# A change to a kernel

A Trainium2 kernel in raw Bass. Each change is traced through the code before it is run; then its result is given, and at the end why.

## The inputs

From the reference program:

~~~python
kernel_name = 'mk_prb_d1_jaxref_r4_515a58'
~~~

The reference program's inputs, by name, type and shape:

~~~text
L0_attn_hidden_states: float32 [1, 2048, 512]
L0_attn_w_qkv: float32 [1536, 512]
L0_attn_w_o: float32 [512, 512]
L0_ffn_gate_W_packed: int32 [4096, 256]
L0_ffn_gate_scales: float32 [4096, 16]
L0_ffn_up_W_packed: int32 [4096, 256]
L0_ffn_up_scales: float32 [4096, 16]
L0_ffn_down_W_packed: int32 [512, 2048]
L0_ffn_down_scales: float32 [512, 128]
~~~

## The kernel

This version passes the check below. Parts that the changes do not touch are left out, as marked.

~~~python
import numpy as np
import concourse.bass as bass
from concourse import mybir
from contextlib import ExitStack
F32 = mybir.dt.float32
F32R = mybir.dt.float32r
BF16 = mybir.dt.bfloat16
F16 = mybir.dt.float16
I32 = mybir.dt.int32
ALU = mybir.AluOpType
ACT = mybir.ActivationFunctionType
AX = mybir.AxisListType
P = 128
S = 2048
H = 512
NH = 16
D = H // NH
MLP = 4096
KT = H // P
TT = S // P
W = 512
TC = S // W
EPS = 1e-5
MASKED = -float(2 ** 100)
NO_MAX = -3.0e38
SCALE = 1.0 / float(np.sqrt(np.float32(D)))
# ... lines 27 to 30 left out
def norm_and_project(nc, x, wqkv_t, qk_scratch, v_scratch, xn_lo_scratch, xn_hi, xn_lo):
    LOADS = 4
    PER = TT // LOADS
    UNITS_QK = 2 * KT * TC
    UNITS = UNITS_QK + TT
    SLOTS = 4
    with ExitStack() as ctx:
        def sb(name, shape, dt):
            return ctx.enter_context(nc.sbuf_tensor(name, shape, dt))
        def sem(name):
            return ctx.enter_context(nc.semaphore(name))
# ... lines 42 to 54 left out
        pt = ctx.enter_context(nc.psum_tensor("pt", [P, 2, W], F32))
        pj = ctx.enter_context(nc.psum_tensor("pj", [P, SLOTS, W], F32))
        x_loaded = [sem(f"x_loaded{i}") for i in range(LOADS)]
# ... lines 58 to 69 left out
        projected = sem("projected")
        hi_made = sem("hi_made")
        lo_made = sem("lo_made")
        stored = [sem(f"stored{i}") for i in range(SLOTS)]
        stored_v = [sem(f"stored_v{i}") for i in range(2)]
        block = ctx.enter_context(nc.Block())
        @block.sync
        def _(sp):
            for i in range(LOADS):
                sp.dma_start(x_sb[:, i * PER:(i + 1) * PER, :],
                             x[i * PER * P:(i + 1) * PER * P, :].rearrange("(t p) h -> p t h", p=P)
                             ).then_inc(x_loaded[i], 16)
                if i < 3:
                    sp.dma_start(w_sb[:, :, i * H:(i + 1) * H],
                                 wqkv_t[:, i * H:(i + 1) * H].rearrange("(k p) o -> p k o", p=P)
                                 ).then_inc(w_loaded[i], 16)
            sp.wait_ge(xn_lo_made, TT)
            sp.dma_start(xn_lo_scratch, xn_lo[:, :, :].bitcast(F32)).then_inc(xn_lo_stored, 16)
            for u in range(UNITS):
                sp.wait_ge(hi_made, u + 1)
                sp.wait_ge(lo_made, u + 1)
                if u < UNITS_QK:
                    ot, tc = divmod(u, TC)
                    rows = slice((ot % KT) * P, (ot % KT + 1) * P)
                    for part, tile in ((0, out_hi), (1, out_lo)):
                        sp.dma_start(qk_scratch[ot // KT, part, rows, tc * W:(tc + 1) * W],
                                     tile[:, u % SLOTS, :].bitcast(F32)).then_inc(stored[u % SLOTS], 16)
                else:
                    tt = u - UNITS_QK
                    sp.dma_start(v_scratch[tt * P:(tt + 1) * P, :, :],
                                 out_v[:, tt % 2, :, :, :].rearrange("p h a d -> p h (a d)").bitcast(F32)
                                 ).then_inc(stored_v[tt % 2], 16)
            sp.wait_ge(xn_lo_stored, 16)
            for s in range(SLOTS):
                sp.wait_ge(stored[s], 32 * (UNITS_QK // SLOTS))
            for s in range(2):
                sp.wait_ge(stored_v[s], 16 * (TT // 2))
        @block.gpsimd
        def _(pool):
            nc.gpsimd.memset(ident[:, :], 0.0).then_inc(ident_made, 1)
            pool.wait_ge(ident_made, 1)
            nc.gpsimd.affine_select(out=ident[:, :], in_=ident[:, :], compare_op=ALU.not_equal, fill=1.0,
                                    base=0, pattern=[[-1, P]], channel_multiplier=1).then_inc(ident_made, 1)
        @block.scalar
        def _(act):
            for i in range(LOADS):
                act.wait_ge(stats_made, (2 * PER + 1) * (i + 1))
                cols = slice(i * PER, (i + 1) * PER)
                nc.scalar.activation(std[:, cols], var_eps[:, cols], ACT.Sqrt).then_inc(std_made, 1)
            for i in range(3):
                act.wait_ge(w_loaded[i], 16)
                nc.scalar.activation(w_hi[:, :, i * H:(i + 1) * H], w_sb[:, :, i * H:(i + 1) * H],
                                     ACT.Copy).then_inc(w_hi_made, 1)
            for tt in range(TT):
                act.wait_ge(transposed, tt + 1)
                nc.scalar.activation(xn_hi[:, :, tt * P:(tt + 1) * P],
                                     pt[:, tt % 2, :].rearrange("p (k t) -> p k t", k=KT),
                                     ACT.Copy).then_inc(xn_hi_made, 1)
            for u in range(UNITS):
                act.wait_ge(projected, u + 1)
                if u < UNITS_QK:
                    if u >= SLOTS:
                        act.wait_ge(stored[u % SLOTS], 32 * (u // SLOTS))
                    nc.scalar.activation(out_hi[:, u % SLOTS, :], pj[:, u % SLOTS, :],
                                         ACT.Copy).then_inc(hi_made, 1)
                else:
                    tt = u - UNITS_QK
                    if tt >= 2:
                        act.wait_ge(stored_v[tt % 2], 16 * (tt // 2))
                    nc.scalar.activation(out_v[:, tt % 2, :, 0, :],
                                         pj[:, u % SLOTS, :].rearrange("p (h d) -> p h d", h=NH),
                                         ACT.Copy).then_inc(hi_made, 1)
# ... lines 142 to 187 left out
        def _(pe):
            pe.wait_ge(ident_made, 2)
            for tt in range(TT):
                pe.wait_ge(xn_made, tt + 1)
                if tt >= 2:
                    pe.wait_ge(xn_lo_made, tt - 1)
                for kt in range(KT):
                    par, half = divmod(kt, 2)
                    first = 2 * P * half + par
                    last = nc.tensor.transpose(pt[:, tt % 2, kt * P:(kt + 1) * P],
                                               x_sb[:, tt, first:first + 2 * P - 1:2], ident[:, :])
                last.then_inc(transposed, 1)
            pe.wait_ge(xn_lo_made, TT)
            for u in range(UNITS):
                if u % (KT * TC) == 0:
                    pe.wait_ge(w_lo_made, u // (KT * TC) + 1)
                if u >= SLOTS:
                    pe.wait_ge(lo_made, u - SLOTS + 1)
                for kt in range(KT):
                    if u < UNITS_QK:
                        ot, tc = divmod(u, TC)
                        o, t = slice(ot * P, (ot + 1) * P), slice(tc * W, (tc + 1) * W)
                        last = mm3(nc, pj[:, u % SLOTS, :], w_hi[:, kt, o], w_lo[:, kt, o],
                                   xn_hi[:, kt, t], xn_lo[:, kt, t], kt == 0, kt == KT - 1)
                    else:
                        tt = u - UNITS_QK
                        o, t = slice(2 * H, 3 * H), slice(tt * P, (tt + 1) * P)
                        last = mm3(nc, pj[:, u % SLOTS, :], xn_hi[:, kt, t], xn_lo[:, kt, t],
                                   w_hi[:, kt, o], w_lo[:, kt, o], kt == 0, kt == KT - 1)
                last.then_inc(projected, 1)
def attention(nc, qk_scratch, v_scratch, sum_scratch, attn_t):
    GROUP = 4
    ROWS = 3 * D
    VW = 3 * D
    CAP = W
    QK_BUFS = GROUP
    V_BUFS = 2
    E_BUFS = 4
    LO_LEAD = 1
    HI_LEAD = 2
    LEAD = 3
    UNITS = [(i, k, min(CAP, P * (i + 1) - k)) for i in range(TT) for k in range(0, P * (i + 1), CAP)]
    NU = len(UNITS)
    STEPS = [(qc, pair, 0 if pair < 2 * qc + 1 else W // 2) for qc in range(TC) for pair in range(2 * qc + 2)]
    NS = len(STEPS)
    WHOLE = {8, 13, 17}
    POOL_HI = set(range(NS))
    POOL_LO = {3, 6, 11, 16}
    LAST = [s for s in range(NS) if s + 1 == NS or STEPS[s + 1][0] != STEPS[s][0]]
    CHAIN = 3 * NS // 4
    BESIDE = {s: [] for s in range(NS)}
    for u in range(NU):
        ahead, s = divmod(CHAIN + u * NS // NU, NS)
        BESIDE[s].append((2 - ahead, u))
    HI = [None if s in WHOLE else "pool" if s in POOL_HI else "act" for s in range(NS)]
    LO = [None if s in WHOLE else "pool" if s in POOL_LO else "dve" for s in range(NS)]
    CREDIT = 4
    def made(parts, who, h, s):
        whole, part = divmod(s, NS)
        return (h + whole) * parts.count(who) + parts[:part + 1].count(who) + CREDIT
    with ExitStack() as ctx:
        def sb(name, shape, dt):
            return ctx.enter_context(nc.sbuf_tensor(name, shape, dt))
        def sem(name):
            return ctx.enter_context(nc.semaphore(name))
        q_stack = [sb(f"q_stack{i}", [P, S], F32R) for i in range(QK_BUFS)]
        k_stack = [sb(f"k_stack{i}", [P, S], F32R) for i in range(QK_BUFS)]
        v_stack = [sb(f"v_stack{i}", [P, TT, VW], F32R) for i in range(V_BUFS)]
        e_sb = sb("e_sb", [P, E_BUFS, 2, W], F32)
        e_hi = sb("e_hi", [P, E_BUFS, 2, W], F32R)
        e_lo = sb("e_lo", [P, E_BUFS, 2, W], F32R)
        lo_sum = sb("lo_sum", [D + 1, 2, W], F32)
        max_part = sb("max_part", [P, TT, TC], F32)
        row_max = sb("row_max", [P, TT], F32)
        rest1 = sb("rest1", [P, TT], F32)
        rest2 = sb("rest2", [P, TT], F32)
# ... lines 264 to 267 left out
        p_st = ctx.enter_context(nc.psum_tensor("p_st", [P, 2, 2, W], F32))
        p_s = ctx.enter_context(nc.psum_tensor("p_s", [P, 2, W], F32))
        p_o = ctx.enter_context(nc.psum_tensor("p_o", [P, 2, W], F32))
# ... lines 271 to 285 left out
        pv_done = sem("pv_done")
        lo_sum_made = sem("lo_sum_made")
        o_free = sem("o_free")
        sums_out = [sem(f"sums_out{i}") for i in range(2)]
        block = ctx.enter_context(nc.Block())
        NC = 6
        def load_qk(sp, h, par):
            rows = bass.ds(h * D, D)
            for strip, part in enumerate((0, 0, 1)):
                sp.dma_start(q_stack[par][strip * D:(strip + 1) * D, :].bitcast(F32),
                             qk_scratch[0, part, rows, :]).then_inc(qk_loaded[par], 16)
            for strip, part in enumerate((0, 1, 0)):
                sp.dma_start(k_stack[par][strip * D:(strip + 1) * D, :].bitcast(F32),
                             qk_scratch[1, part, rows, :]).then_inc(qk_loaded[par], 16)
        def load_v(sp, h, par):
            for part, col in ((0, 2 * D), (1, 0)):
                sp.dma_start(v_stack[par][:, :, col:col + D].bitcast(F32),
                             v_scratch[:, bass.ds(2 * h + part, 1), :].rearrange("(t p) a d -> p t (a d)", p=P)
                             ).then_inc(v_loaded[par], 16)
        @block.sync
        def _(sp):
            load_qk(sp, 0, 0)
            load_v(sp, 0, 0)
            for h in range(1, QK_BUFS - 1):
                load_qk(sp, h, h)
            def group(g, last):
                for j in range(GROUP):
                    h = g * GROUP + j
                    sp.wait_ge(pv_done, h * NS + E_BUFS)
                    if not (last and j + 1 >= GROUP):
                        load_v(sp, h + 1, (j + 1) % V_BUFS)
                    if not (last and j + QK_BUFS - 1 >= GROUP):
                        load_qk(sp, h + QK_BUFS - 1, (j + QK_BUFS - 1) % QK_BUFS)
                    for qc in range(TC):
                        sp.wait_ge(lo_sum_made, h * TC + qc + 1)
                        sp.dma_start(sum_scratch[bass.ds(h, 1), qc * W:(qc + 1) * W],
                                     lo_sum[D:D + 1, qc % 2, :]).then_inc(sums_out[qc % 2], 16)
            sp.sem_inc(sums_out[0], 16)
            sp.sem_inc(sums_out[1], 16)
            with sp.Fori(0, NH // GROUP - 1) as g:
                group(g, False)
            group(NH // GROUP - 1, True)
            for s in sums_out:
                sp.wait_ge(s, 16 * (NH * TC // 2 + 1))
        def ahead(g, j, s, steps, last):
            dj, s = divmod(s + steps, NS)
            if last and j + dj >= GROUP:
                return None
            return g * GROUP + j + dj, (j + dj) % GROUP, s
        def make_hi(eng, h, s):
# ... lines 336 to 341 left out
            else:
                eng.sem_inc(pool_turns, 1)
                nc.gpsimd.tensor_scalar(e_hi[:, s % E_BUFS, :, 0:w], e_sb[:, s % E_BUFS, :, 0:w], 1.0, 1.0, ALU.mult,
                                        ALU.mult).then_inc(hi_made["pool"], 1)
        def make_lo(eng, h, s):
            who, w = LO[s], W - STEPS[s][2]
# ... lines 348 to 353 left out
        def _(pool):
            nc.gpsimd.memset(ident[:, :], 0.0).then_inc(consts, 1)
            nc.gpsimd.memset(mask_q[:, :], 0.0).then_inc(consts, 1)
            nc.gpsimd.memset(mask_k[:, 0:P], MASKED).then_inc(consts, 1)
            nc.gpsimd.memset(mask_k[:, P:], 0.0).then_inc(consts, 1)
            nc.gpsimd.memset(max_cols[:, :, :], 0.0).then_inc(consts, 1)
            nc.gpsimd.memset(max_part[:, :, :], NO_MAX).then_inc(consts, 1)
            pool.wait_ge(consts, NC)
            nc.gpsimd.affine_select(out=ident[:, :], in_=ident[:, :], compare_op=ALU.not_equal, fill=1.0,
                                    base=0, pattern=[[-1, P]], channel_multiplier=1).then_inc(consts, 1)
            nc.gpsimd.affine_select(out=mask_q[:, :], in_=mask_q[:, :], compare_op=ALU.is_ge, fill=MASKED,
                                    base=0, pattern=[[-1, P]], channel_multiplier=1).then_inc(consts, 1)
            nc.gpsimd.affine_select(out=mask_k[:, P:], in_=mask_k[:, P:], compare_op=ALU.is_ge, fill=MASKED,
                                    base=0, pattern=[[1, P]], channel_multiplier=-1).then_inc(consts, 1)
            pool.wait_ge(consts, NC + 3)
            pool.sem_inc(hi_made["pool"], CREDIT)
            pool.sem_inc(lo_made["pool"], CREDIT)
            def hi(h, s):
                if HI[s] == "pool":
                    make_hi(pool, h, s)
            def lo(h, s):
                if LO[s] == "pool":
                    make_lo(pool, h, s)
            def group(g, last):
                for j in range(GROUP):
                    for s in range(NS):
                        if (at := ahead(g, j, s, HI_LEAD, last)) is not None:
                            hi(at[0], at[2])
                        if (at := ahead(g, j, s, LO_LEAD, last)) is not None:
                            lo(at[0], at[2])
            for s in range(HI_LEAD):
                hi(0, s)
            for s in range(LO_LEAD):
                lo(0, s)
            with pool.Fori(0, NH // GROUP - 1) as g:
                group(g, False)
            group(NH // GROUP - 1, True)
# ... lines 391 to 421 left out
            def group(g, last):
                for j in range(GROUP):
                    h = g * GROUP + j
                    final = last and j == GROUP - 1
                    for s in range(NS):
                        if (at := ahead(g, j, s, LEAD - 1, last)) is not None and HI[at[2]] == "act":
                            make_hi(act, at[0], at[2])
                        if (at := ahead(g, j, s, LEAD, last)) is not None:
                            exps(at[0], at[2])
                        if s >= NS - TC and not final:
                            max_row(h + 1, (j + 1) % QK_BUFS, s - (NS - TC))
                        if s - 1 in LAST:
                            lower_part(h, s - 1)
                    lower_part(h, NS - 1)
# ... lines 436 to 439 left out
        def _(dve):
# ... lines 441 to 457 left out
            def split_max(h, first=False):
# ... lines 459 to 473 left out
                nc.vector.tensor_copy(max_cols[:, :, ROWS + 2], rest2[:, :]).then_inc(max_split, 1)
            def add_parts(g, h, j, qc):
                dve.wait_ge(lo_sum_made, h * TC + qc + 1)
                nc.vector.tensor_tensor(attn_t[j * D:(j + 1) * D, bass.ds(g * S + qc * W, W)],
                                        p_o[2 * D:VW, qc % 2, :], lo_sum[0:D, qc % 2, :],
                                        ALU.add).then_inc(o_free, 1)
            for u in range(NU):
                unit_max(0, u)
# ... lines 482 to 485 left out
            for s in range(LO_LEAD):
                if LO[s] == "dve":
                    make_lo(dve, 0, s)
            def group(g, last):
                for j in range(GROUP):
                    h = g * GROUP + j
                    for s in range(NS):
                        if s == CHAIN and not (last and j + 1 >= GROUP):
                            split_max(h + 1)
                        if (at := ahead(g, j, s, LO_LEAD, last)) is not None and LO[at[2]] == "dve":
                            make_lo(dve, at[0], at[2])
                        for heads, u in BESIDE[s]:
                            if not (last and j + heads >= GROUP):
                                unit_max(h + heads, u)
                        if s - 1 in LAST:
                            add_parts(g, h, j, STEPS[s - 1][0])
                    add_parts(g, h, j, TC - 1)
            with dve.Fori(0, NH // GROUP - 1) as g:
                group(g, False)
            group(NH // GROUP - 1, True)
        @block.tensor
# ... lines 507 to 585 left out
            def group(g, last):
                for j in range(GROUP):
                    h = g * GROUP + j
                    pe.wait_ge(v_loaded[j % V_BUFS], (g * (GROUP // V_BUFS) + j // V_BUFS + 1) * 32)
                    for s in range(NS):
                        if (at := ahead(g, j, s, LEAD, last)) is not None:
                            scores_t(*at)
                        for heads, u in BESIDE[s]:
                            if last and j + heads >= GROUP:
                                continue
                            par = (j + heads) % QK_BUFS
                            if u == 0:
                                pe.wait_ge(qk_loaded[par], (g + (j + heads) // QK_BUFS + 1) * 96)
                            scores(h + heads, par, u)
                        if s >= NS - TC and not (last and j + 1 >= GROUP):
                            turn_max(h + 1, s - (NS - TC))
                        product_v(h, j % V_BUFS, s)
            with pe.Fori(0, NH // GROUP - 1) as g:
                group(g, False)
            group(NH // GROUP - 1, True)
def output_projection(nc, x_t, wo_t, sum_scratch, rsum_scratch, xn_lo_scratch, xn_lo, acc):
    SUMS = NH * S // P
    with ExitStack() as ctx:
        def sb(name, shape, dt):
            return ctx.enter_context(nc.sbuf_tensor(name, shape, dt))
        def sem(name):
            return ctx.enter_context(nc.semaphore(name))
        sums = sb("sums", [P, SUMS], F32)
        rsums = sb("rsums", [P, SUMS], F32)
        wo_sb = sb("wo_sb", [P, KT, H], F32)
        rows = sb("rsum_rows", [P, NH // 4, S], F32)
        xt_sb = sb("xt_sb", [P, KT, S], F32)
        po = ctx.enter_context(nc.psum_tensor("po", [P, 2, KT, W], F32))
        loaded = sem("sums_loaded")
        wo_loaded = sem("wo_loaded")
        x_loaded = sem("xt_loaded")
        xn_lo_loaded = sem("xn_lo_loaded")
        inverted = sem("inverted")
        stored = sem("rsums_stored")
        rows_loaded = [sem(f"rows_loaded{g}") for g in range(NH // 4)]
        normalised = sem("normalised")
        projected = sem("o_projected")
        added = sem("o_added")
        block = ctx.enter_context(nc.Block())
        @block.sync
        def _(sp):
            sp.dma_start(sums[:, :], sum_scratch.rearrange("h (a b) -> (h a) b", b=SUMS)).then_inc(loaded, 16)
            sp.dma_start(wo_sb[:, :, :], wo_t.rearrange("(k p) o -> p k o", p=P)).then_inc(wo_loaded, 16)
            sp.dma_start(xt_sb[:, :, :], x_t.rearrange("(k p) t -> p k t", p=P)).then_inc(x_loaded, 16)
            sp.dma_start(xn_lo[:, :, :].bitcast(F32), xn_lo_scratch).then_inc(xn_lo_loaded, 16)
            sp.wait_ge(inverted, 1)
            sp.dma_start(rsum_scratch.rearrange("h (a b) -> (h a) b", b=SUMS), rsums[:, :]).then_inc(stored, 16)
            sp.wait_ge(stored, 16)
            for g in range(NH // 4):
                for j in range(4):
                    sp.dma_start(rows[j * D:(j + 1) * D, g, :],
                                 rsum_scratch[4 * g + j, :].partition_broadcast(D)).then_inc(rows_loaded[g], 16)
            sp.wait_ge(xn_lo_loaded, 16)
        @block.vector
        def _(dve):
            dve.wait_ge(loaded, 16)
            nc.vector.reciprocal(rsums[:, :], sums[:, :]).then_inc(inverted, 1)
            for g in range(NH // 4):
                dve.wait_ge(rows_loaded[g], 64)
                cols = slice(g * S, (g + 1) * S)
                nc.vector.tensor_tensor(acc[:, cols], acc[:, cols], rows[:, g, :],
                                        ALU.mult).then_inc(normalised, 1)
            dve.wait_ge(x_loaded, 16)
            for tc in range(TC):
                dve.wait_ge(projected, tc + 1)
                t = slice(tc * W, (tc + 1) * W)
                nc.vector.tensor_tensor(acc[:, :].rearrange("p (k t) -> p k t", k=KT)[:, :, t], xt_sb[:, :, t],
                                        po[:, tc % 2, :, :], ALU.add).then_inc(added, 1)
        @block.tensor
        def _(pe):
            pe.wait_ge(wo_loaded, 16)
            pe.wait_ge(normalised, NH // 4)
            for tc in range(TC):
                if tc >= 2:
                    pe.wait_ge(added, tc - 1)
                for ot in range(KT):
                    for g in range(NH // 4):
                        last = nc.tensor.matmul(po[:, tc % 2, ot, :], wo_sb[:, g, ot * P:(ot + 1) * P],
                                                acc[:, g * S + tc * W:g * S + (tc + 1) * W],
                                                start=g == 0, stop=g == NH // 4 - 1)
                last.then_inc(projected, 1)
def feed_forward(nc, gate_p, up_p, gate_up_s, down_p, down_s, xn_hi, xn_lo, acc, out_t):
    CN = 2 * P
    CHUNKS = MLP // CN
    PAIR = 2
    ROUND = PAIR * TC
    NB = 8
    REP = P // NB
    GELU_A = 0.044715
    GELU_B = 0.7978845608028654
    CODE_SCALE = float(2 ** 14)
    with ExitStack() as ctx:
        acc = acc[:, :].rearrange("p (k t) -> p k t", k=KT)
        def sb(name, shape, dt):
            return ctx.enter_context(nc.sbuf_tensor(name, shape, dt))
        def sem(name):
            return ctx.enter_context(nc.semaphore(name))
        packed = [sb(f"packed{i}", [P, 3, W], I32) for i in range(2)]
        scales = [sb(f"scales{i}", [P, 3, W], F32) for i in range(2)]
        high = sb("high", [P, W], I32)
        pair = sb("pair", [P, W], I32)
        magnitude = sb("magnitude", [P, W], I32)
# ... lines 693 to 695 left out
        gate = sb("gate", [P, 2, W], F32)
        poly = sb("poly", [P, 2, W], F32)
        inter = sb("inter", [P, 2, W], F32)
        i_hi = sb("i_hi", [P, 2, 2, W], F32R)
        i_lo = sb("i_lo", [P, 2, 2, W], F32R)
        p_gate = ctx.enter_context(nc.psum_tensor("p_gate", [P, 2, W], F32))
        p_up = ctx.enter_context(nc.psum_tensor("p_up", [P, 2, W], F32))
        p_out = ctx.enter_context(nc.psum_tensor("p_out", [P, KT, W], F32))
        loaded = [sem(f"ffn_loaded{i}") for i in range(2)]
        unpacked = sem("unpacked")
        weight_hi = sem("weight_hi")
        weight_lo = sem("weight_lo")
# ... lines 708 to 718 left out
        added = sem("added")
        out_stored = sem("out_stored")
        block = ctx.enter_context(nc.Block())
        def load_chunk(sp, c, par):
            cols = bass.ds(c * CN, CN)
            for m, pk in enumerate((gate_p, up_p)):
                sp.dma_start(packed[par][:, m, :].rearrange("p (k n) -> p k n", k=2),
                             pk[:, cols].rearrange("(k p) n -> p k n", p=P)).then_inc(loaded[par], 16)
            sp.dma_start(packed[par][:, 2, :], down_p[bass.ds(c * P, P), :]).then_inc(loaded[par], 16)
            for b in range(NB):
                rows = slice(b * REP, (b + 1) * REP)
                sp.dma_start(scales[par][rows, 0:2, :].rearrange("p m (k n) -> p m k n", k=2),
                             gate_up_s[:, :, b, cols].partition_broadcast(REP)).then_inc(loaded[par], 16)
                sp.dma_start(scales[par][rows, 2, :], down_s[bass.ds(c * NB + b, 1), :].rearrange("a h -> (a h)")
                             .partition_broadcast(REP)).then_inc(loaded[par], 16)
        LOADED = 16 * (3 + 2 * NB)
        @block.sync
        def _(sp):
            load_chunk(sp, 0, 0)
            load_chunk(sp, 1, 1)
            def round_(i, last):
                for half in range(PAIR):
                    c = PAIR * i + half
                    if not last:
                        sp.wait_ge(weight_lo, 3 * (c + 1))
                        load_chunk(sp, c + 2, half)
            with sp.Fori(0, CHUNKS // PAIR - 1) as i:
                round_(i, False)
            for tc in range(TC):
                sp.wait_ge(added, (CHUNKS - 1) * TC + tc + 2)
                sp.dma_start(out_t[:, tc * W:(tc + 1) * W].rearrange("(k p) t -> p k t", p=P),
                             acc[:, :, tc * W:(tc + 1) * W]).then_inc(out_stored, 16)
            sp.wait_ge(out_stored, 16 * TC)
        def steps(eng, body):
            with eng.Fori(0, CHUNKS // PAIR - 1) as i:
                for j in range(ROUND):
                    body(i, j, False, j % TC == 3)
            for j in range(ROUND):
                body(CHUNKS // PAIR - 1, j, j == ROUND - 1, j % TC == 3 or j >= TC)
# ... lines 758 to 760 left out
        def _(act):
            def hi_weights(c, par, m, first=False):
                act.wait_ge(unpacked, 7 * (3 * c + m + 1))
                if not first:
                    act.wait_ge(*((up_done, (c - 1) * TC + 1) if m < 2 else (down_done, (c - 1) * TC + 2)))
                nc.scalar.activation(w_hi[par][:, m, :, :], weight[:, :, :], ACT.Copy,
                                     scale=CODE_SCALE).then_inc(weight_hi, 1)
            def elementwise(n, buf):
                act.wait_ge(gate_done, n + 1)
                act.wait_ge(gelu_done, n + 1)
                nc.scalar.activation(gate[:, :, :], p_gate[:, :, :], ACT.Copy).then_inc(gate_out, 1)
                nc.scalar.activation(poly[:, :, :], p_gate[:, :, :], ACT.Square).then_inc(gate_out, 1)
                act.wait_ge(poly_done, 2 * n + 2)
                act.wait_ge(i_lo_done, n + 1)
                nc.scalar.activation(inter[:, :, :], poly[:, :, :], ACT.Tanh, scale=GELU_B).then_inc(tanh_done, 1)
                act.wait_ge(inter_done, n + 2)
                act.wait_ge(down_done, n + 1)
                nc.scalar.activation(i_hi[:, buf, :, :], inter[:, :, :], ACT.Copy).then_inc(i_hi_done, 1)
            def body(i, j, final, no_weights):
                if not no_weights:
                    c, par, _ = next_chunk(i, j)
                    hi_weights(c, par, j % TC)
                if not final:
                    elementwise(ROUND * i + j + 1, (j + 1) % 2)
            act.sem_inc(gate_out, 2)
            for m in range(3):
                hi_weights(0, 0, m, first=True)
            elementwise(0, 0)
            steps(act, body)
        @block.gpsimd
        def _(pool):
            def elementwise(n):
                pool.wait_ge(gate_out, 2 * n + 4)
                pool.sem_inc(pool_turns, 1)
                nc.gpsimd.tensor_scalar(poly[:, :, :], poly[:, :, :], GELU_A, 1.0, ALU.mult,
                                        ALU.add).then_inc(poly_done, 1)
                pool.wait_ge(poly_done, 2 * n + 1)
                nc.gpsimd.tensor_tensor(poly[:, :, :], poly[:, :, :], gate[:, :, :], ALU.mult).then_inc(poly_done, 1)
            def body(i, j, final, no_weights):
                if not final:
                    elementwise(ROUND * i + j + 1)
            elementwise(0)
            steps(pool, body)
        @block.vector
        def _(dve):
            def unpack(c, par, m, loads, first=False):
                k = 3 * c + m
                pk = packed[par][:, m, :]
                def own(step):
                    dve.wait_ge(unpacked, 7 * k + step)
                dve.wait_ge(loaded[par], LOADED * loads)
                if not (first and m == 0):
                    own(0)
                    dve.wait_ge(weight_lo, k)
                nc.vector.tensor_scalar(high[:, :], pk, 0xF0, 12, ALU.bitwise_and,
                                        ALU.logical_shift_left).then_inc(unpacked, 1)
                nc.vector.tensor_scalar(pair[:, :], pk, 0x0F, None, ALU.bitwise_and).then_inc(unpacked, 1)
                own(2)
                nc.vector.tensor_tensor(pair[:, :], pair[:, :], high[:, :], ALU.bitwise_or).then_inc(unpacked, 1)
                own(3)
                nc.vector.tensor_scalar(magnitude[:, :], pair[:, :], 0x00070007, 9, ALU.bitwise_and,
                                        ALU.logical_shift_left).then_inc(unpacked, 1)
                nc.vector.tensor_scalar(high[:, :], pair[:, :], 0x00080008, 12, ALU.bitwise_and,
                                        ALU.logical_shift_left).then_inc(unpacked, 1)
                own(5)
                nc.vector.tensor_tensor(magnitude[:, :], magnitude[:, :], high[:, :],
                                        ALU.bitwise_or).then_inc(unpacked, 1)
                own(6)
                codes = magnitude[:, :].bitcast(F16).rearrange("p (n a) -> p a n", a=2)
                sc = scales[par][:, m, :].unsqueeze(1).broadcast_to([P, 2, W])
                nc.vector.tensor_tensor(weight[:, :, :], codes, sc, ALU.mult).then_inc(unpacked, 1)
            def lo_weights(c, par, m):
                dve.wait_ge(weight_hi, 3 * c + m + 1)
                nc.vector.scalar_tensor_tensor(w_lo[par][:, m, :, :], weight[:, :, :], CODE_SCALE,
                                               w_hi[par][:, m, :, :].bitcast(F32), ALU.mult,
                                               ALU.subtract).then_inc(weight_lo, 1)
            def elementwise(n, buf):
                dve.wait_ge(tanh_done, n + 1)
                nc.vector.scalar_tensor_tensor(inter[:, :, :], inter[:, :, :], 1.0, gate[:, :, :],
                                               ALU.add, ALU.mult).then_inc(gelu_done, 1)
                dve.wait_ge(gelu_done, n + 2)
                dve.wait_ge(up_done, n + 2)
                nc.vector.scalar_tensor_tensor(inter[:, :, :], inter[:, :, :], 0.5, p_up[:, :, :],
                                               ALU.mult, ALU.mult).then_inc(inter_done, 1)
                dve.wait_ge(i_hi_done, n + 1)
                nc.vector.tensor_tensor(i_lo[:, buf, :, :], inter[:, :, :], i_hi[:, buf, :, :].bitcast(F32),
                                        ALU.subtract).then_inc(i_lo_done, 1)
            def body(i, j, final, no_weights):
# ... lines 849 to 856 left out
                here = acc[:, :, (j % TC) * W:(j % TC + 1) * W]
                nc.vector.tensor_tensor(here, here, p_out[:, :, :], ALU.add).then_inc(added, 1)
            dve.sem_inc(gelu_done, 1)
            dve.sem_inc(i_lo_done, 1)
            dve.sem_inc(inter_done, 1)
            dve.sem_inc(added, 1)
            for m in range(3):
                unpack(0, 0, m, 1, first=True)
                lo_weights(0, 0, m)
            elementwise(0, 0)
            steps(dve, body)
        @block.tensor
        def _(pe):
            def gate_and_up(i, j, n):
                par = j // TC % 2
                tokens = slice((j % TC) * W, (j % TC + 1) * W)
                for m, bank, free, done in ((0, p_gate, gate_out, gate_done), (1, p_up, inter_done, up_done)):
                    if j % TC == 0:
                        pe.wait_ge(weight_lo, 3 * (PAIR * i + j // TC) + m + 1)
                    pe.wait_ge(free, 2 * n + 2 if m == 0 else n + 1)
                    for nt in range(2):
                        for kt in range(KT):
# ... lines 879 to 883 left out
            def down(i, j, n):
# ... lines 885 to 887 left out
                pe.wait_ge(i_lo_done, n + 2)
                pe.wait_ge(added, n + 1)
                for ot in range(KT):
                    for nt in range(2):
# ... lines 892 to 900 left out
                down(i, j, n)
            pe.sem_inc(up_done, 1)
            pe.sem_inc(down_done, 2)
            gate_and_up(0, 0, 0)
            steps(pe, body)
def layer(nc, x, x_t, wqkv_t, wo_t, gate_p, up_p, gate_up_s, down_p, down_s, out_t):
    qk_scratch = nc.dram_tensor("qk_scratch", (2, 2, H, S), F32).ap()
    v_scratch = nc.dram_tensor("v_scratch", (S, 2 * NH, D), F32).ap()
    sum_scratch = nc.dram_tensor("sum_scratch", (NH, S), F32).ap()
    rsum_scratch = nc.dram_tensor("rsum_scratch", (NH, S), F32).ap()
    xn_lo_scratch = nc.dram_tensor("xn_lo_scratch", (P, KT, S), F32).ap()
    with nc.sbuf_tensor("xn_hi", [P, KT, S], F32R) as xn_hi:
        with nc.sbuf_tensor("xn_lo_made", [P, KT, S], F32R) as xn_lo:
            norm_and_project(nc, x, wqkv_t, qk_scratch, v_scratch, xn_lo_scratch, xn_hi, xn_lo)
        with nc.sbuf_tensor("acc", [P, KT * S], F32) as acc:
            attention(nc, qk_scratch, v_scratch, sum_scratch, acc)
            with nc.sbuf_tensor("xn_lo", [P, KT, S], F32R) as xn_lo:
                output_projection(nc, x_t, wo_t, sum_scratch, rsum_scratch, xn_lo_scratch, xn_lo, acc)
                feed_forward(nc, gate_p, up_p, gate_up_s, down_p, down_s, xn_hi, xn_lo, acc, out_t)
def kernel(**inputs):
    import numpy as _np
    import concourse.bacc as _bacc
# ... lines 923 to 933 left out
        "gate_p": by_tiles(a["ffn_gate_W_packed"]),
        "up_p": by_tiles(a["ffn_up_W_packed"]),
        "gate_up_s": _np.stack([by_tiles(a["ffn_gate_scales"]), by_tiles(a["ffn_up_scales"])])
# ... lines 937 to 942 left out
    for name, v in laid.items():
        v = _np.ascontiguousarray(v)
        arrays[f"in_{name}"] = v
        args.append(nc.dram_tensor(f"in_{name}", v.shape, _mybir.dt.from_np(v.dtype), kind="ExternalInput").ap())
    args.append(nc.dram_tensor("out_t", (H, S), _mybir.dt.float32, kind="ExternalOutput").ap())
# ... lines 948 to 951 left out
~~~

## The check

Each version is built for the chip and then run in the instruction-level simulator with its race detector on. The run must end, and the outputs must be finite and agree with the reference within bounds. A version can fail by a data race, a semaphore race, a deadlock, NaN or inf, wrong values, a read of memory that it has not written, or a refusal by the build. The simulator fills memory that was never written with NaN and refuses most reads of bytes that still belong to an earlier tile.

## Change 1, to the kernel above

~~~diff
--- before.py
+++ after.py
@@ -215,7 +215,7 @@
                         last = mm3(nc, pj[:, u % SLOTS, :], xn_hi[:, kt, t], xn_lo[:, kt, t],
                                    w_hi[:, kt, o], w_lo[:, kt, o], kt == 0, kt == KT - 1)
                 last.then_inc(projected, 1)
-def attention(nc, qk_scratch, v_scratch, sum_scratch, attn_t):
+def attention(nc, qk_scratch, v_scratch, sum_scratch, wo_t, wo_sb, attn_t):
     GROUP = 4
     ROWS = 3 * D
     VW = 3 * D
@@ -241,6 +241,12 @@
         BESIDE[s].append((2 - ahead, u))
     HI = [None if s in WHOLE else "pool" if s in POOL_HI else "act" for s in range(NS)]
     LO = [None if s in WHOLE else "pool" if s in POOL_LO else "dve" for s in range(NS)]
+    NORMALISE = [[] for s in range(NS)]
+    for n in range((NH // GROUP - 1) * TC):
+        NORMALISE[2 + n].append((n // TC, n % TC))
+    for qc in range(TC - 1):
+        NORMALISE[LAST[qc] + 4].append((NH // GROUP - 1, qc))
+    ORDER = [piece for pieces in NORMALISE for piece in pieces] + [(NH // GROUP - 1, TC - 1)]
     CREDIT = 4
     def made(parts, who, h, s):
         whole, part = divmod(s, NS)
@@ -257,6 +263,7 @@
         e_hi = sb("e_hi", [P, E_BUFS, 2, W], F32R)
         e_lo = sb("e_lo", [P, E_BUFS, 2, W], F32R)
         lo_sum = sb("lo_sum", [D + 1, 2, W], F32)
+        recip = sb("recip", [P, W], F32)
         max_part = sb("max_part", [P, TT, TC], F32)
         row_max = sb("row_max", [P, TT], F32)
         rest1 = sb("rest1", [P, TT], F32)
@@ -286,6 +293,11 @@
         pv_done = sem("pv_done")
         lo_sum_made = sem("lo_sum_made")
         o_free = sem("o_free")
+        rows_loaded = [sem(f"rows_loaded{g}") for g in range(NH // GROUP)]
+        last_rows = [sem(f"last_rows{qc}") for qc in range(TC)]
+        inverted = sem("inverted")
+        normalised = sem("normalised")
+        wo_loaded = sem("wo_loaded")
         sums_out = [sem(f"sums_out{i}") for i in range(2)]
         block = ctx.enter_context(nc.Block())
         NC = 6
@@ -297,6 +309,10 @@
             for strip, part in enumerate((0, 1, 0)):
                 sp.dma_start(k_stack[par][strip * D:(strip + 1) * D, :].bitcast(F32),
                              qk_scratch[1, part, rows, :]).then_inc(qk_loaded[par], 16)
+        sum_rows = [t[:, :].bitcast(F32) for t in (q_stack[0], k_stack[0], q_stack[1], k_stack[1])]
+        def load_sums(sp, h, loaded, cols=slice(0, S)):
+            sp.dma_start(sum_rows[h // GROUP][h % GROUP * D:(h % GROUP + 1) * D, cols],
+                         sum_scratch[h, cols].partition_broadcast(D)).then_inc(loaded, 16)
         def load_v(sp, h, par):
             for part, col in ((0, 2 * D), (1, 0)):
                 sp.dma_start(v_stack[par][:, :, col:col + D].bitcast(F32),
@@ -308,6 +324,21 @@
             load_v(sp, 0, 0)
             for h in range(1, QK_BUFS - 1):
                 load_qk(sp, h, h)
+            sp.dma_start(wo_sb[:, :, :], wo_t.rearrange("(k p) o -> p k o", p=P)).then_inc(wo_loaded, 16)
+            def sums_of_earlier_heads(h):
+                for sums in sums_out:
+                    sp.wait_ge(sums, 16 * (TC // 2 * h + 1))
+                j = h % GROUP
+                if j == 1:
+                    for e in range(2 * GROUP):
+                        load_sums(sp, e, rows_loaded[e // GROUP])
+                elif j == 2:
+                    for e in range(2 * GROUP, 3 * GROUP):
+                        load_sums(sp, e, rows_loaded[2])
+                    for e in range(3 * GROUP, h):
+                        load_sums(sp, e, rows_loaded[3])
+                elif j == 3:
+                    load_sums(sp, h - 1, rows_loaded[3])
             def group(g, last):
                 for j in range(GROUP):
                     h = g * GROUP + j
@@ -320,13 +351,17 @@
                         sp.wait_ge(lo_sum_made, h * TC + qc + 1)
                         sp.dma_start(sum_scratch[bass.ds(h, 1), qc * W:(qc + 1) * W],
                                      lo_sum[D:D + 1, qc % 2, :]).then_inc(sums_out[qc % 2], 16)
+                        if last and qc == 0 and j > 0:
+                            sums_of_earlier_heads(h)
+                        if last and j == GROUP - 1:
+                            sp.wait_ge(sums_out[qc % 2], 16 * (h * (TC // 2) + qc // 2 + 2))
+                            load_sums(sp, h, last_rows[qc], slice(qc * W, (qc + 1) * W))
             sp.sem_inc(sums_out[0], 16)
             sp.sem_inc(sums_out[1], 16)
             with sp.Fori(0, NH // GROUP - 1) as g:
                 group(g, False)
             group(NH // GROUP - 1, True)
-            for s in sums_out:
-                sp.wait_ge(s, 16 * (NH * TC // 2 + 1))
+            sp.wait_ge(wo_loaded, 16)
         def ahead(g, j, s, steps, last):
             dj, s = divmod(s + steps, NS)
             if last and j + dj >= GROUP:
@@ -486,10 +521,28 @@
             for s in range(LO_LEAD):
                 if LO[s] == "dve":
                     make_lo(dve, 0, s)
+            def normalise(g, qc):
+                cols = slice(qc * W, (qc + 1) * W)
+                if g < NH // GROUP - 1:
+                    dve.wait_ge(rows_loaded[g], 16 * GROUP)
+                else:
+                    dve.wait_ge(rows_loaded[g], 16 * (GROUP - 1))
+                    dve.wait_ge(last_rows[qc], 16)
+                    dve.wait_ge(o_free, (NH - 1) * TC + qc + 3)
+                n = ORDER.index((g, qc))
+                if n:
+                    dve.wait_ge(normalised, n)
+                nc.vector.reciprocal(recip[:, :], sum_rows[g][:, cols]).then_inc(inverted, 1)
+                dve.wait_ge(inverted, n + 1)
+                chunk = attn_t[:, g * S + qc * W:g * S + (qc + 1) * W]
+                nc.vector.tensor_tensor(chunk, chunk, recip[:, :], ALU.mult).then_inc(normalised, 1)
             def group(g, last):
                 for j in range(GROUP):
                     h = g * GROUP + j
                     for s in range(NS):
+                        if last and j == GROUP - 1:
+                            for piece in NORMALISE[s]:
+                                normalise(*piece)
                         if s == CHAIN and not (last and j + 1 >= GROUP):
                             split_max(h + 1)
                         if (at := ahead(g, j, s, LO_LEAD, last)) is not None and LO[at[2]] == "dve":
@@ -500,6 +553,8 @@
                         if s - 1 in LAST:
                             add_parts(g, h, j, STEPS[s - 1][0])
                     add_parts(g, h, j, TC - 1)
+                if last:
+                    normalise(g, TC - 1)
             with dve.Fori(0, NH // GROUP - 1) as g:
                 group(g, False)
             group(NH // GROUP - 1, True)
@@ -603,73 +658,8 @@
             with pe.Fori(0, NH // GROUP - 1) as g:
                 group(g, False)
             group(NH // GROUP - 1, True)
-def output_projection(nc, x_t, wo_t, sum_scratch, rsum_scratch, xn_lo_scratch, xn_lo, acc):
-    SUMS = NH * S // P
-    with ExitStack() as ctx:
-        def sb(name, shape, dt):
-            return ctx.enter_context(nc.sbuf_tensor(name, shape, dt))
-        def sem(name):
-            return ctx.enter_context(nc.semaphore(name))
-        sums = sb("sums", [P, SUMS], F32)
-        rsums = sb("rsums", [P, SUMS], F32)
-        wo_sb = sb("wo_sb", [P, KT, H], F32)
-        rows = sb("rsum_rows", [P, NH // 4, S], F32)
-        xt_sb = sb("xt_sb", [P, KT, S], F32)
-        po = ctx.enter_context(nc.psum_tensor("po", [P, 2, KT, W], F32))
-        loaded = sem("sums_loaded")
-        wo_loaded = sem("wo_loaded")
-        x_loaded = sem("xt_loaded")
-        xn_lo_loaded = sem("xn_lo_loaded")
-        inverted = sem("inverted")
-        stored = sem("rsums_stored")
-        rows_loaded = [sem(f"rows_loaded{g}") for g in range(NH // 4)]
-        normalised = sem("normalised")
-        projected = sem("o_projected")
-        added = sem("o_added")
-        block = ctx.enter_context(nc.Block())
-        @block.sync
-        def _(sp):
-            sp.dma_start(sums[:, :], sum_scratch.rearrange("h (a b) -> (h a) b", b=SUMS)).then_inc(loaded, 16)
-            sp.dma_start(wo_sb[:, :, :], wo_t.rearrange("(k p) o -> p k o", p=P)).then_inc(wo_loaded, 16)
-            sp.dma_start(xt_sb[:, :, :], x_t.rearrange("(k p) t -> p k t", p=P)).then_inc(x_loaded, 16)
-            sp.dma_start(xn_lo[:, :, :].bitcast(F32), xn_lo_scratch).then_inc(xn_lo_loaded, 16)
-            sp.wait_ge(inverted, 1)
-            sp.dma_start(rsum_scratch.rearrange("h (a b) -> (h a) b", b=SUMS), rsums[:, :]).then_inc(stored, 16)
-            sp.wait_ge(stored, 16)
-            for g in range(NH // 4):
-                for j in range(4):
-                    sp.dma_start(rows[j * D:(j + 1) * D, g, :],
-                                 rsum_scratch[4 * g + j, :].partition_broadcast(D)).then_inc(rows_loaded[g], 16)
-            sp.wait_ge(xn_lo_loaded, 16)
-        @block.vector
-        def _(dve):
-            dve.wait_ge(loaded, 16)
-            nc.vector.reciprocal(rsums[:, :], sums[:, :]).then_inc(inverted, 1)
-            for g in range(NH // 4):
-                dve.wait_ge(rows_loaded[g], 64)
-                cols = slice(g * S, (g + 1) * S)
-                nc.vector.tensor_tensor(acc[:, cols], acc[:, cols], rows[:, g, :],
-                                        ALU.mult).then_inc(normalised, 1)
-            dve.wait_ge(x_loaded, 16)
-            for tc in range(TC):
-                dve.wait_ge(projected, tc + 1)
-                t = slice(tc * W, (tc + 1) * W)
-                nc.vector.tensor_tensor(acc[:, :].rearrange("p (k t) -> p k t", k=KT)[:, :, t], xt_sb[:, :, t],
-                                        po[:, tc % 2, :, :], ALU.add).then_inc(added, 1)
-        @block.tensor
-        def _(pe):
-            pe.wait_ge(wo_loaded, 16)
-            pe.wait_ge(normalised, NH // 4)
-            for tc in range(TC):
-                if tc >= 2:
-                    pe.wait_ge(added, tc - 1)
-                for ot in range(KT):
-                    for g in range(NH // 4):
-                        last = nc.tensor.matmul(po[:, tc % 2, ot, :], wo_sb[:, g, ot * P:(ot + 1) * P],
-                                                acc[:, g * S + tc * W:g * S + (tc + 1) * W],
-                                                start=g == 0, stop=g == NH // 4 - 1)
-                last.then_inc(projected, 1)
-def feed_forward(nc, gate_p, up_p, gate_up_s, down_p, down_s, xn_hi, xn_lo, acc, out_t):
+def project_and_feed_forward(nc, x_t, xn_lo_scratch, gate_p, up_p, gate_up_s, down_p, down_s, xn_hi, xn_lo, wo_sb,
+                             acc, out_t):
     CN = 2 * P
     CHUNKS = MLP // CN
     PAIR = 2
@@ -685,8 +675,9 @@
             return ctx.enter_context(nc.sbuf_tensor(name, shape, dt))
         def sem(name):
             return ctx.enter_context(nc.semaphore(name))
-        packed = [sb(f"packed{i}", [P, 3, W], I32) for i in range(2)]
-        scales = [sb(f"scales{i}", [P, 3, W], F32) for i in range(2)]
+        packed = [sb("packed", [P, 3, W], I32)[:, :, :], wo_sb[:, 0:3, :].bitcast(I32)]
+        scales = [sb(f"scales{i}", [P, 2, W], F32) for i in range(2)]
+        down_scales = [sb("down_scales", [P, W], F32)[:, :], wo_sb[:, 3, :]]
         high = sb("high", [P, W], I32)
         pair = sb("pair", [P, W], I32)
         magnitude = sb("magnitude", [P, W], I32)
@@ -701,6 +692,15 @@
         p_gate = ctx.enter_context(nc.psum_tensor("p_gate", [P, 2, W], F32))
         p_up = ctx.enter_context(nc.psum_tensor("p_up", [P, 2, W], F32))
         p_out = ctx.enter_context(nc.psum_tensor("p_out", [P, KT, W], F32))
+        xt_slots = [gate, poly, inter, scales[1]]
+        def xt_slot(tc, half):
+            return xt_slots[2 * (tc % 2) + half][:, :, :]
+        def wo_banks(tc, half):
+            return p_out[:, 2 * half:2 * half + 2, :] if tc % 2 else (p_gate, p_up)[half][:, :, :]
+        xt_loaded = [sem(f"xt_loaded{tc}") for tc in range(TC)]
+        xn_lo_loaded = sem("xn_lo_loaded")
+        wo_projected = sem("wo_projected")
+        wo_added = sem("wo_added")
         loaded = [sem(f"ffn_loaded{i}") for i in range(2)]
         unpacked = sem("unpacked")
         weight_hi = sem("weight_hi")
@@ -727,14 +727,25 @@
             sp.dma_start(packed[par][:, 2, :], down_p[bass.ds(c * P, P), :]).then_inc(loaded[par], 16)
             for b in range(NB):
                 rows = slice(b * REP, (b + 1) * REP)
-                sp.dma_start(scales[par][rows, 0:2, :].rearrange("p m (k n) -> p m k n", k=2),
+                sp.dma_start(scales[par][rows, :, :].rearrange("p m (k n) -> p m k n", k=2),
                              gate_up_s[:, :, b, cols].partition_broadcast(REP)).then_inc(loaded[par], 16)
-                sp.dma_start(scales[par][rows, 2, :], down_s[bass.ds(c * NB + b, 1), :].rearrange("a h -> (a h)")
+                sp.dma_start(down_scales[par][rows, :], down_s[bass.ds(c * NB + b, 1), :].rearrange("a h -> (a h)")
                              .partition_broadcast(REP)).then_inc(loaded[par], 16)
         LOADED = 16 * (3 + 2 * NB)
         @block.sync
         def _(sp):
             load_chunk(sp, 0, 0)
+            for tc in range(TC):
+                for half in range(2):
+                    if tc >= 2:
+                        sp.wait_ge(wo_added, 2 * (tc - 2) + half + 1)
+                    rows = slice(half * 2 * P, (half + 1) * 2 * P)
+                    sp.dma_start(xt_slot(tc, half), x_t[rows, tc * W:(tc + 1) * W]
+                                 .rearrange("(k p) t -> p k t", p=P)).then_inc(xt_loaded[tc], 16)
+                if tc == 1:
+                    sp.dma_start(xn_lo[:, :, :].bitcast(F32), xn_lo_scratch).then_inc(xn_lo_loaded, 16)
+            sp.wait_ge(wo_projected, TC)
+            sp.wait_ge(wo_added, 2 * TC)
             load_chunk(sp, 1, 1)
             def round_(i, last):
                 for half in range(PAIR):
@@ -785,6 +796,7 @@
             act.sem_inc(gate_out, 2)
             for m in range(3):
                 hi_weights(0, 0, m, first=True)
+            act.wait_ge(wo_added, 2 * TC)
             elementwise(0, 0)
             steps(act, body)
         @block.gpsimd
@@ -827,7 +839,7 @@
                                         ALU.bitwise_or).then_inc(unpacked, 1)
                 own(6)
                 codes = magnitude[:, :].bitcast(F16).rearrange("p (n a) -> p a n", a=2)
-                sc = scales[par][:, m, :].unsqueeze(1).broadcast_to([P, 2, W])
+                sc = (scales[par][:, m, :] if m < 2 else down_scales[par]).unsqueeze(1).broadcast_to([P, 2, W])
                 nc.vector.tensor_tensor(weight[:, :, :], codes, sc, ALU.mult).then_inc(unpacked, 1)
             def lo_weights(c, par, m):
                 dve.wait_ge(weight_hi, 3 * c + m + 1)
@@ -860,9 +872,15 @@
             dve.sem_inc(i_lo_done, 1)
             dve.sem_inc(inter_done, 1)
             dve.sem_inc(added, 1)
-            for m in range(3):
-                unpack(0, 0, m, 1, first=True)
-                lo_weights(0, 0, m)
+            for tc in range(TC):
+                if tc < 3:
+                    unpack(0, 0, tc, 1, first=True)
+                    lo_weights(0, 0, tc)
+                dve.wait_ge(xt_loaded[tc], 32)
+                dve.wait_ge(wo_projected, tc + 1)
+                for half in range(2):
+                    nc.vector.tensor_tensor(acc[:, 2 * half:2 * half + 2, tc * W:(tc + 1) * W], xt_slot(tc, half),
+                                            wo_banks(tc, half), ALU.add).then_inc(wo_added, 1)
             elementwise(0, 0)
             steps(dve, body)
         @block.tensor
@@ -901,22 +919,35 @@
                 down(i, j, n)
             pe.sem_inc(up_done, 1)
             pe.sem_inc(down_done, 2)
+            for tc in range(TC):
+                for half in range(2):
+                    if tc >= 2:
+                        pe.wait_ge(wo_added, 2 * (tc - 2) + half + 1)
+                    for i in range(2):
+                        ot = 2 * half + i
+                        for g in range(KT):
+                            last = nc.tensor.matmul(wo_banks(tc, half)[:, i, :], wo_sb[:, g, ot * P:(ot + 1) * P],
+                                                    acc[:, g, tc * W:(tc + 1) * W], start=g == 0, stop=g == KT - 1)
+                last.then_inc(wo_projected, 1)
+            pe.wait_ge(xn_lo_loaded, 16)
+            pe.wait_ge(wo_added, 2 * (TC - 1))
             gate_and_up(0, 0, 0)
+            pe.wait_ge(wo_added, 2 * TC)
             steps(pe, body)
 def layer(nc, x, x_t, wqkv_t, wo_t, gate_p, up_p, gate_up_s, down_p, down_s, out_t):
     qk_scratch = nc.dram_tensor("qk_scratch", (2, 2, H, S), F32).ap()
     v_scratch = nc.dram_tensor("v_scratch", (S, 2 * NH, D), F32).ap()
     sum_scratch = nc.dram_tensor("sum_scratch", (NH, S), F32).ap()
-    rsum_scratch = nc.dram_tensor("rsum_scratch", (NH, S), F32).ap()
     xn_lo_scratch = nc.dram_tensor("xn_lo_scratch", (P, KT, S), F32).ap()
     with nc.sbuf_tensor("xn_hi", [P, KT, S], F32R) as xn_hi:
         with nc.sbuf_tensor("xn_lo_made", [P, KT, S], F32R) as xn_lo:
             norm_and_project(nc, x, wqkv_t, qk_scratch, v_scratch, xn_lo_scratch, xn_hi, xn_lo)
-        with nc.sbuf_tensor("acc", [P, KT * S], F32) as acc:
-            attention(nc, qk_scratch, v_scratch, sum_scratch, acc)
+        with (nc.sbuf_tensor("acc", [P, KT * S], F32) as acc,
+              nc.sbuf_tensor("wo_sb", [P, KT, H], F32) as wo_sb):
+            attention(nc, qk_scratch, v_scratch, sum_scratch, wo_t, wo_sb, acc)
             with nc.sbuf_tensor("xn_lo", [P, KT, S], F32R) as xn_lo:
-                output_projection(nc, x_t, wo_t, sum_scratch, rsum_scratch, xn_lo_scratch, xn_lo, acc)
-                feed_forward(nc, gate_p, up_p, gate_up_s, down_p, down_s, xn_hi, xn_lo, acc, out_t)
+                project_and_feed_forward(nc, x_t, xn_lo_scratch, gate_p, up_p, gate_up_s, down_p, down_s,
+                                         xn_hi, xn_lo, wo_sb, acc, out_t)
 def kernel(**inputs):
     import numpy as _np
     import concourse.bacc as _bacc
~~~

### Trace

1. Diff in order:
- `attention` gains `wo_t, wo_sb`.
- `NORMALISE`/`ORDER` schedule 16 pieces.
- `recip` [P,W] is added, with semaphores `rows_loaded` (4), `last_rows` (4), `inverted`, `normalised` and `wo_loaded`.
- `sum_rows` aliases q_stack[0], k_stack[0], q_stack[1], k_stack[1].
- Sync loads wo and the sums; the final `sums_out` waits become one on `wo_loaded`.
- Vector gets `normalise`.
- `output_projection` is removed.
- The feed-forward function aliases packed[1] and down_scales[1] onto `wo_sb`, and x_t slots onto gate, poly, inter and scales[1].
- The wo product uses p_gate/p_up (even tc) and p_out (odd tc); the new waits are on `wo_projected`, `wo_added`, `xt_loaded` and `xn_lo_loaded`.
- `layer` holds `wo_sb` over both blocks.

2. Schedule. NS = 2+4+6+8 = 20, and LAST = 1, 5, 11, 19. Groups 0..2 give 12 pieces at s = 2..13. Group 3 gives s = 5, 9, 15, plus one at the end. At s=5 the list is (0,3), (3,0); at s=9 it is (1,3), (3,1). `ORDER` flattens the same lists, so `n` is the execution position, 0..15. `wait_ge(normalised, n)` covers reuse of `recip`, and `wait_ge(inverted, n + 1)` covers its read.

3. Are the stacks free when sums overwrite them? In the last group heads 12..15 use stacks 0..3. At h=13, after `lo_sum_made` for qc 0, heads 0..7 go to q_stack[0] and k_stack[0]. PE has by then finished a product of head 13, so it is past every read of head 12; the Trainium skill's TensorE page says matmuls complete in program order. At h=14, heads 8..13 go to stack 1, last used by head 13. Refills are stopped by `if not (last and j + QK_BUFS - 1 >= GROUP)`, and `max_row(h + 1, (j + 1) % QK_BUFS, ...)` at j=0 writes stack 1 for head 13, before head 13's products. Closed.

4. Counts for the rows. rows_loaded[0..2] each get 4 DMAs = 64, the value waited for. rows_loaded[3] gets heads 12, 13 at h=14 and head 14 at h=15 = 48 = 16*(GROUP-1). Head 15 comes by column through `last_rows[qc]`, 16 each. All four groups are covered on all 128 partitions.

5. Can a `sums_out` wait be met by mixed increments? At h=13, qc=0, the wait is 16*27 on both. DMA (13,0) is already issued on sums_out[0], so partial increments matter if (12,2) is still open. lo_sum[:,0] was rewritten for (13,0), which needs (12,2) finished; that wait lies in `lower_part`, not fully printed. The initial credit of 16 and two buffers fit such a wait. On sums_out[1] only (12,3) can be open. For h=15 the value is 16*(30 + qc//2 + 2): 512, 512, 528, 528. Sync waits after its own DMA, so 528 is the total the removed final waits asked for. DRAM reads follow those waits.

6. Ordering of attn_t. For group 3, add_parts(15,qc) is its 61+qc-th increment of `o_free`; the wait is 60+qc+3. That matches exactly with a start credit of 2, the depth of `p_o`. The credit line is among those left out; nothing printed contradicts it. add_parts (15,0), (15,1), (15,2) are issued at s = 2, 6, 12, before their pieces at 5, 9, 15. For earlier groups the rows come from a chain head 13 product (head 14 for group 2), lo_sum, sync, DMA, and PE needs `o_free` of head 12 to reuse `p_o`; Vector adds for heads up to 11 are therefore complete.

7. Can Vector block what it waits for? At s=5 it waits for last_rows[0]. Sync first needs `pv_done` 304; lows for steps up to 5 have been issued by then, so PE can pass step 3 on either reading of the credit. The Scalar queue's `lower_part(15,1)` is at its s=2, behind exps(5), which needs scores and a buffer freed by step 1. No ring appears. s=9 and s=15 leave the same margin; `unit_max` is skipped in head 15.

8. Space, attention. Large pieces in KiB: xn_hi 32, acc 32, wo_sb 8, q/k 64, v 12, e 48, lo_sum 4, recip 2 = 202, or 206848 bytes. max_part and the three statistics add 448. ident, mask_q, mask_k and max_cols (at least 99 columns wide) have unprinted dtypes. At bf16 they take at least 256+256+512+3168 = 4192, total at least 211488 against about 208 KiB. At fp32 they take at least 8384, total at least 215680, over. The three-part split into `rest1`, `rest2` suits bf16, but the deciding lines are left out; the total cannot be formed.

9. Space, feed-forward. Old: 96 (xn_hi, acc, xn_lo) + packed 12 + scales 12 + high/pair/magnitude 6 + weight 4 + w_hi/w_lo 48 + gate/poly/inter 12 + i_hi/i_lo 16 = 206, sizes of weight, w_hi and w_lo being taken from their uses. New: 96 + 8 + 6 + 8 + 2 + 6 + 4 + 48 + 12 + 16 = 206. Unchanged.

10. wo product. For tc=0, PE writes p_gate and p_up, and for tc=1 all of p_out. For tc=2, half 0 waits wo_added ≥ 1 and half 1 waits ≥ 2, the very reads of those banks; tc=3 waits 3 and 4. Vector overwrites acc columns of tc after `wait_ge(wo_projected, tc + 1)`, when all four g reads of them are done. Later tc read other columns.

11. x_t slots. tc=0 gate, poly; tc=1 inter, scales[1]; tc=2, 3 reuse them behind the same wo_added values. xt_loaded[tc] gets 2×16 = 32. Chunk 0 uses packed[0], scales[0], down_scales[0], none aliased. load_chunk 1 follows wo_projected ≥ 4 and wo_added ≥ 8, so wo_sb and scales[1] are dead.

12. Entry to the main loop. PE waits wo_added ≥ 6, freeing p_gate and p_up of tc=2, then `gate_and_up(0, 0, 0)` may write them while Vector reads p_out of tc=3: different banks. Wait 8 precedes `down`. Scalar waits 8 before writing gate, poly, inter. Vector's later add on acc follows tanh_done, which follows Scalar's wait of 8. xn_lo is awaited by PE.

13. Do interleaved unpacks ring? unpack(0,0,tc) needs loaded[0], hi weights from Scalar (issued before its new wait) and weight_lo; none needs PE. For the wo product PE needs wo_sb and acc, and for tc=2 and 3 also wo_added of the earlier tc. Sync tc=2 needs wo_added 1. No ring.

14. Removed waits. The rsum round trip vanishes with its scratch. Attention ends with wo_loaded; row loads are all awaited by Vector. Operands: fp32 Vector reciprocal in SBUF, adds with one PSUM input, fp32 matmuls into one bank each; all legal.

15. Weighing. No printed line gives a fault. The riskiest access is the DMA of sums into stacks 0 and 1, closed by the `lo_sum_made` wait of the next head. The residual risk is attention space (H) and the unseen credit of `o_free`. The forecast is a pass.

Verdict before the run: it passes the check (chance of passing: 83 in 100).

### Result

The version passed the check.

## Why change 1 passed

A near version failed with a data race:

~~~text
RaceCondition: Single-core race (core 0)
WRITE(acc) without proper synchronization with prior op READ(acc) which is PE instruction #3885, but this WRITE is only synchronized with PE instructions through #3880.
Prior Instruction I-10469 :  PE Matmult out=[dt.float32@p_up_set+512:[[1024, 128], [1, 512]]] in=[dt.float32@acc_set:[[8192, 128], [1, 512]], dt.float32@wo_sb_set+384:[[2048, 128], [1, 128]]] start_tensor_calc=True stop_tensor_calc=False tile_size=(128, 128) tile_position=(0, 0) 
[cut]
~~~

From that version to this one:

~~~diff
--- before.py
+++ after.py
@@ -745,5 +745,5 @@
                 if tc == 1:
                     sp.dma_start(xn_lo[:, :, :].bitcast(F32), xn_lo_scratch).then_inc(xn_lo_loaded, 16)
-            sp.wait_ge(wo_projected, 2 * TC)
+            sp.wait_ge(wo_projected, TC)
             sp.wait_ge(wo_added, 2 * TC)
             load_chunk(sp, 1, 1)
@@ -878,6 +878,6 @@
                     lo_weights(0, 0, tc)
                 dve.wait_ge(xt_loaded[tc], 32)
+                dve.wait_ge(wo_projected, tc + 1)
                 for half in range(2):
-                    dve.wait_ge(wo_projected, 2 * tc + half + 1)
                     nc.vector.tensor_tensor(acc[:, 2 * half:2 * half + 2, tc * W:(tc + 1) * W], xt_slot(tc, half),
                                             wo_banks(tc, half), ALU.add).then_inc(wo_added, 1)
@@ -929,5 +929,5 @@
                             last = nc.tensor.matmul(wo_banks(tc, half)[:, i, :], wo_sb[:, g, ot * P:(ot + 1) * P],
                                                     acc[:, g, tc * W:(tc + 1) * W], start=g == 0, stop=g == KT - 1)
-                    last.then_inc(wo_projected, 1)
+                last.then_inc(wo_projected, 1)
             pe.wait_ge(xn_lo_loaded, 16)
             pe.wait_ge(wo_added, 2 * (TC - 1))
~~~

Each output tile of the wo product reads every `g` row of `acc[:, g, tc * W:(tc + 1) * W]`, and Vector writes its sum back into those same columns. This is where the near version broke. A finished half of the output does not free half of the input.

In the near version `last.then_inc(wo_projected, 1)` fired per half, and Vector waited for `2 * tc + half + 1`. After half 0 it wrote `acc[:, 0:2, ...]` while half 1 still read rows 0 and 1. The message fits exactly. PE #3885 writes `p_up_set+512` and reads `acc_set` at offset 0 and `wo_sb_set+384`, which is tc 0, ot 3, g 0. Four matmuls of ot 2 and this one follow #3880, the last of half 0 and the last instruction the write was ordered behind.

The passing version increments once per tc, after ot 3, and Vector runs `dve.wait_ge(wo_projected, tc + 1)` before both halves. The deciding rule is plain write-after-read, seen in the code and reported by the message. The Trainium skill's TensorE page adds that matmuls complete in program order, so one increment on the last is enough.

On a chip. No chip run of this version is shown, and a pass in the simulator leaves that open.

The trace in hindsight. The forecast was right. Step 10 decided it: it quoted `wait_ge(wo_projected, tc + 1)` and tied it to the finished reads of `acc`, the hazard that the near run shows. Step 15 ranked the sums DMA as riskiest instead. Recounted: 16*27 = 432, 528, 304, 48, o_free 61+qc, 211488 bytes as a minimum and 206 KiB all hold. Steps 5 (`lower_part`), 6 (the `o_free` credit), 8 (dtypes and widths) and 9 (sizes taken from uses) rested on left-out lines. The pass settles that attention fits and that the credit lets every wait be met. No race was reported on the sums path.

To carry over. When a matmul result is added back in place over its own moving operand, check that the write waits for the last output tile that reads those columns, not for the tile whose result it adds. Splitting such a wait into halves needs the input reads split the same way.
